# A change to a kernel

A Trainium2 kernel in raw Bass. Each change is traced through the code before it is run; then its result is given, and at the end why.

## The inputs

From the reference program:

~~~python
kernel_name = 'mk_flamingo_gated_d1_seqx_r4_8d9d30'
~~~

The reference program's inputs, by name, type and shape:

~~~text
x: float32 [2, 1024, 256]
ctx_1024: float32 [2, 77, 256]
mask_BxS_ff1: float32 [2, 1024]
mask_BxS2_ik0: int32 [2, 77]
g_xattn: float32 [1]
g_ffn: float32 [1]
L0_xattn_Ws: float32 [256, 256]
L0_xattn_W: float32 [256, 256]
L0_xattn_w: float32 [256, 1]
L0_xattn_b: float32 [1, 256]
L0_xattn_Wcw: float32 [1, 256]
L0_xattn_bcw: float32 [1]
L0_xattn_Wcb: float32 [1, 256]
L0_xattn_bcb: float32 [1]
L0_ffn_router_w: float32 [8, 256]
L0_ffn_w1: float32 [8, 1024, 256]
L0_ffn_w2: float32 [8, 256, 1024]
~~~

## The kernel

This version passes the check below.

~~~python
from contextlib import ExitStack
import concourse.bass as bass
from concourse import mybir
ALU = mybir.AluOpType
ACT = mybir.ActivationFunctionType
AX = mybir.AxisListType
F32 = mybir.dt.float32
I32 = mybir.dt.int32
U32 = mybir.dt.uint32
P = 128
B, S, D, T = 2, 1024, 256, 77
E, H = 8, 1024
DC, HC = D // P, H // P
NTOK = B * S
QT = 512
NQ, TPQ = NTOK // QT, QT // P
CG = 4
RS = -(-T // CG)
TP = RS * CG
NBLK = RS * DC
HB = 4
NEG = 1e30
FILL = -3e38
EPS = 1e-5
TABLES = (5, 6, 6)
BASE = (0, 5, 11, 17)
SURE = 17
def worst_case():
    lost = {0}
    for n, q, base in zip(TABLES, (1, 2, 3), BASE):
        after = set()
        for w in lost:
            left = 2 * QT * q - P * base + w
            for f in range(max(0, -(-(left - E * (P - 1)) // P)), left // P + 1):
                short = n - f
                if short <= 0:
                    after.add(w)
                elif q == len(TABLES):
                    raise AssertionError("a partial tile in the last early table")
                else:
                    least = -(-short * (left - P * f) // E)
                    after |= set(range(w, w + max(0, P * short - least) + 1))
        lost = after
    return SURE + max((2 * NTOK - P * SURE + w + E * (P - 1)) // P for w in lost)
NT = worst_case()
NT_LAST = NT - SURE
TABLES = TABLES + (NT_LAST,)
CAP = NTOK + P
PADROW = E * CAP
NROWS = PADROW + P
META = 1 + E
ROW = D + META
P_LINKS = 1
FIRST_Q, FIRST_K = 1, 22
def in_register(eng, value):
    return value if isinstance(value, int) else eng.to_reg(value)
class Link:
    def __init__(self, eng, sem, base):
        self.eng, self.sem, self.base, self.n = eng, sem, base, 0
    def __call__(self, ins, first=None):
        self.n += 1
        ins.then_inc(self.sem, 1)
        value = self.base + self.n
        if first:
            value = in_register(self.eng, value)
            self.eng.wait_ge(*first)
        self.eng.wait_ge(self.sem, value)
def flamingo_moe(nc, x, ctxT, mask, columns, scalars, Ws, W, router, w1, w2, out):
    with ExitStack() as ctx:
        def sb(name, shape, dt=F32):
            return ctx.enter_context(nc.sbuf_tensor(name, shape, dt))
        def sem(name):
            return ctx.enter_context(nc.semaphore(name))
        w1_st = sb("w1_st", [P, 2, DC, H])
        w2_sb = sb("w2_sb", [P, E, HC, D])
        featT = sb("featT", [P, DC, NQ, QT])
        hbuf = sb("hbuf", [P, HB, CG, QT])
        x_res = sb("x_res", [P, TPQ, D])
        x2T = sb("x2T", [P, DC, QT])
        rows = sb("rows", [P, TPQ, ROW])
        W_sb = sb("W_sb", [P, DC, D])
        sc = sb("sc", [P, TPQ, TP])
        tmp = sb("tmp", [P, 2, TPQ, TP])
        rhoT = tmp[:].rearrange("p a t c -> p (a t c)")[:, 0:QT]
        ident = sb("ident", [P, P])
        before = sb("before", [P, P])
        ones = sb("ones", [P, P])
        wpad = sb("wpad", [P, DC, 64])
        txtb = sb("txtb", [P, DC, B, TP])
        cwb = sb("cwb", [P, B, 2, TP])
        mneg = sb("mneg", [P, B, TP])
        cols = sb("cols", [P, 4, DC])
        rT = sb("rT", [P, DC, E])
        gs = sb("gs", [P, 4])
        tg = sb("tg", [P, 2])
        negh = sb("negh", [P, TPQ])
        stats = sb("stats", [P, TPQ, 6])
        mv = sb("mv", [P, NTOK // P, 2])
        var = sb("var", [P, TPQ])
        rstd = sb("rstd", [P, NTOK // P])
        stats2 = sb("stats2", [P, TPQ, 6])
        mv2 = sb("mv2", [P, TPQ, 2])
        var2 = sb("var2", [P, TPQ])
        rstd2 = sb("rstd2", [P, TPQ])
        mx = sb("mx", [P, TPQ])
        den = sb("den", [P, TPQ])
        ws = sb("ws", [P, 2, TPQ])
        wt = sb("wt", [P, 2, TPQ])
        ab = sb("ab", [P, 3, TPQ])
        lg = sb("lg", [P, TPQ, E])
        top = sb("top", [P, TPQ, E])
        topi = sb("topi", [P, TPQ, E], U32)
        topf = sb("topf", [P, TPQ, 2])
        pick = sb("pick", [P, 3, TPQ, E])
        dl = sb("dl", [P, TPQ, E])
        zs = sb("zs", [P, TPQ])
        cum = sb("cum", [P, TPQ + 1, E])
        pos = sb("pos", [P, TPQ, E])
        sel = tmp[:].rearrange("p a t c -> p (a t c)")[:, 0:2 * TPQ * E].rearrange(
            "p (a t e) -> p a t e", a=2, t=TPQ)
        slotf = sb("slotf", [P, 2, TPQ])
        slot = sb("slot", [P, 2, TPQ], I32)
        region = sb("region", [P, E])
        tokid = sb("tokid", [P, NTOK // P], I32)
        iota8 = sb("iota8", [P, E])
        iotan = sb("iotan", [P, NT_LAST])
        iota16 = sb("iota16", [P, 2 * E])
        left = sb("left", [P, E])
        full_i = sb("full_i", [P, E], I32)
        full = sb("full", [P, E])
        key = sb("key", [P, E])
        beats = sb("beats", [P, E, E])
        first = sb("first", [P, 2 * E])
        end = sb("end", [P, 2 * E])
        length = sb("length", [P, 2 * E])
        taken = sb("taken", [P, 2 * E])
        grain = sb("grain", [P, 2 * E])
        start = sb("start", [P, E])
        shift = sb("shift", [P, E])
        place_at = sb("place_at", [P, 2 * E])
        worked = sb("worked", [P, E])
        owns = sb("owns", [P, 2, NT_LAST, 2 * E])
        what = sb("what", [P, 2, NT_LAST, 2 * E])
        tabf = sb("tabf", [P, 2, NT_LAST])
        tab_e = sb("tab_e", [P, NT], I32)
        tab_r = sb("tab_r", [P, NT], I32)
        tab_o = sb("tab_o", [P, NT, E])
        pad_r = sb("pad_r", [P, E], I32)
        pad = sb("pad", [P, ROW])
        xs = sb("xs", [P, 2, ROW])
        xsT = sb("xsT", [P, DC, P])
        meta = sb("meta", [P, 4, 2])
        gates = sb("gates", [P, 2, E])
        hgT = sb("hgT", [P, 2, HC, P])
        y_sb = sb("y_sb", [P, 2, D])
        xp = hgT[:, 1].rearrange("p c d -> p (c d)").rearrange("p (t d) -> p t d", t=TPQ)
        xnT = hgT[:, 0].rearrange("p c d -> p (c d)").rearrange("p (c k) -> p c k", c=DC)
        Ws_sb = x2T[:].rearrange("p c k -> p (c k)")[:, 0:DC * D].rearrange("p (c d) -> p c d", c=DC)
        ctx_sb = x2T[:].rearrange("p c k -> p (c k)")[:, DC * D:DC * (D + B * TP)].rearrange("p (c t) -> p c t", c=DC)
        wrep = x_res[:].rearrange("p t d -> p (t d)")[:, 0:2 * DC * P].rearrange("p (k c m) -> p k c m", k=2, c=DC)
        mask_i = sc[:, 0:B, :].bitcast(I32)
        xn = rows[:, :, 0:D]
        scratch = nc.dram_tensor("row_scratch", [NROWS, ROW], F32, kind="Internal").ap()
        def bank(name, n=1):
            return ctx.enter_context(nc.psum_tensor(name, [P, n * 512], F32))
        rho = [bank("rho0"), bank("rho1")]
        misc = [bank("misc0"), bank("misc1")]
        h_ps = bank("h_ps", 2)
        xsT_bank = bank("xsT_bank")
        y_bank = bank("y_bank")
        y_ps = y_bank[:, 0:D]
        xsT_ps = xsT_bank[:, 0:D]
        consts_in = sem("consts_in")
        x_in = sem("x_in")
        text_in = sem("text_in")
        W_in = sem("W_in")
        w_in = sem("w_in")
        fill_in = sem("fill_in")
        pads_in = sem("pads_in")
        pool_const = sem("pool_const")
        dve_const = sem("dve_const")
        gate_t = sem("gate_t")
        setup_ps = sem("setup_ps")
        setup_sb = sem("setup_sb")
        p_link = sem("p_link")
        mv_ok = sem("mv_ok")
        s_link = sem("s_link")
        r_link = sem("r_link")
        padrow_ok = sem("padrow_ok")
        var1_ok = sem("var1_ok")
        rstd1_ok = sem("rstd1_ok")
        xn_ok = sem("xn_ok")
        xnT_ps_ok = sem("xnT_ps_ok")
        xnT_sb_ok = sem("xnT_sb_ok")
        feat_ps_ok = sem("feat_ps_ok")
        feat_sb_ok = sem("feat_sb_ok")
        sum_ok = sem("sum_ok")
        h_ok = sem("h_ok")
        h_used = sem("h_used")
        rhoT_ok = sem("rhoT_ok")
        rho_ps_ok = sem("rho_ps_ok")
        shifted_ok = sem("shifted_ok")
        exp_ok = sem("exp_ok")
        ws_ok = sem("ws_ok")
        wt_ok = sem("wt_ok")
        xres_in = sem("xres_in")
        x1_ok = sem("x1_ok")
        x1_out = sem("x1_out")
        rstd2_ok = sem("rstd2_ok")
        x2_ok = sem("x2_ok")
        x2T_ps_ok = sem("x2T_ps_ok")
        x2T_sb_ok = sem("x2T_sb_ok")
        lg_ps_ok = sem("lg_ps_ok")
        pick_ok = sem("pick_ok")
        rexp_ok = sem("rexp_ok")
        count_ps_ok = sem("count_ps_ok")
        rows_ok = sem("rows_ok")
        scattered = sem("scattered")
        table_ok = sem("table_ok")
        xs_in = [sem("xs_in0"), sem("xs_in1")]
        w1_in = [sem("w1_in0"), sem("w1_in1")]
        xsT_ps_ok = sem("xsT_ps_ok")
        xsT_ok = sem("xsT_ok")
        h_ps_ok = sem("h_ps_ok")
        hg_ok = sem("hg_ok")
        meta_ok = sem("meta_ok")
        y_ps_ok = sem("y_ps_ok")
        y_ok = sem("y_ok")
        added = sem("added")
        N_CONST = 4
        POOL_CONSTS = 11
        DVE_CONSTS = 5
        x_rows = x.rearrange("b s d -> (b s) d").rearrange("(t p) d -> p t d", p=P)
        out_rows = out.rearrange("(t p) d -> p t d", p=P)
        PE_P = {13 * k + d: (k + 1, s) for k in range(NQ - 1)
                for d, s in ((1, "turn"), (4, "project0"), (6, "project1"))}
        DVE_P = {13 * k + d: (k + 1, s) for k in range(NQ - 1)
                 for d, s in ((0, "stats"), (3, "norm"), (6, "turned"), (9, "projected0"), (11, "projected1"))}
        PE_S = {4: "turn_x2", 5: "logits", 7: "count"}
        ACT_S = {(1, 2): "exp", (2, 3): "tanh", (8, 1): "exp_router"}
        DVE_S = {3: ("scores_out",), 4: ("mask",), 5: ("gates",), 6: ("x1", "stats"), 8: ("x2",), 9: ("x2T",),
                 10: ("top2",), 11: ("place",), 14: ("ranks",), 16: ("table",)}
        UP = tuple(62 + 8 * i for i in range(5)) + tuple(106 + 8 * i for i in range(7))
        EARLY = len(UP)
        TURN = (59,) + tuple(u + 3 for u in UP[:4]) + tuple(u - 5 for u in UP[5:]) + (UP[-1] + 3,)
        DOWN = tuple(u + 12 for u in UP[:4]) + (102,) + tuple(u + 12 for u in UP[5:])
        GELU = tuple(u + 6 for u in UP)
        XOUT = tuple(t + 5 for t in TURN)
        YOUT = tuple(d + 7 for d in DOWN)
        LAST = NQ * NBLK
        PE_TILE = {}
        for name, places in (("up0", UP), ("up1", tuple(u + 2 for u in UP)), ("turn", TURN),
                             ("down0", DOWN), ("down1", tuple(d + 2 for d in DOWN))):
            for i, g in enumerate(places):
                if g < LAST:
                    PE_TILE.setdefault(g, []).append((name, i))
        ACT_TILE = {g: i for i, g in enumerate(GELU) if g < LAST}
        DVE_TILE = {}
        for name, places in (("x", XOUT), ("y", YOUT)):
            for i, g in enumerate(places):
                if g < LAST:
                    DVE_TILE.setdefault(g, []).append((name, i))
        assert sum(len(v) for v in PE_TILE.values()) == 5 * EARLY + 1 - 3
        assert len(ACT_TILE) == EARLY - 1 and sum(len(v) for v in DVE_TILE.values()) == 2 * EARLY + 1 - 3
        DIRECT0 = range(0, NBLK, 3)
        def summed(q, k):
            n = CG if k // DC < RS - 1 else T - CG * (RS - 1)
            if q == 0:
                return n, n - (1 if n == CG and k in DIRECT0 else 0)
            return n, n - (3 if k < 7 else 1 if k < 13 else 0)
        QUADS = (NT - 1 - (SURE + 1)) // 4
        LOOP_END = SURE + 1 + 4 * QUADS
        block = ctx.enter_context(nc.Block())
        @block.sync
        def _(sp):
            sp.dma_start(xp, x_rows[:, 0:TPQ, :]).then_inc(x_in, 16)
            sp.dma_start(Ws_sb, Ws.rearrange("(c p) e -> p c e", p=P)).then_inc(text_in, 16)
            sp.dma_start(ctx_sb.rearrange("p c (b t) -> p (c b) t", b=B)[:, :, 0:T], ctxT).then_inc(text_in, 16)
            sp.dma_start(cols[:], columns).then_inc(consts_in, 16)
            sp.dma_start(W_sb[:], W.rearrange("(c p) e -> p c e", p=P)).then_inc(W_in, 16)
            sp.dma_start(mask_i[:, :, 0:T], mask.partition_broadcast(P)).then_inc(consts_in, 16)
            sp.dma_start(gs[:], scalars.partition_broadcast(P)).then_inc(consts_in, 16)
            sp.dma_start(rT[:], router).then_inc(consts_in, 16)
            for q in range(1, NQ):
                sp.wait_ge(xn_ok, q)
                sp.dma_start(xp, x_rows[:, TPQ * q:TPQ * (q + 1), :]).then_inc(x_in, 16)
            for e in range(E):
                sp.dma_start(w2_sb[:, e], w2[:, e]).then_inc(w_in, 16)
            sp.wait_ge(pool_const, POOL_CONSTS)
            sp.dma_start(scratch[PADROW:NROWS, :], pad[:]).then_inc(fill_in, 16)
            def res_load(q):
                if q == 0:
                    sp.wait_ge(setup_ps, 4)
                else:
                    sp.wait_ge(x1_out, 16 * q)
                    sp.wait_ge(x2_ok, q)
                sp.dma_start(x_res[:], x_rows[:, TPQ * q:TPQ * (q + 1), :]).then_inc(xres_in, 16)
            def x1_store(q):
                sp.wait_ge(x1_ok, q + 1)
                sp.dma_start(out_rows[:, TPQ * q:TPQ * (q + 1), :], x_res[:]).then_inc(x1_out, 16)
            def pads(nth):
                sp.wait_ge(padrow_ok, nth + 1)
                for e in range(E):
                    r = sp.value_load(pad_r[0:1, e:e + 1], min_val=0, max_val=NROWS - P)
                    sp.dma_start(scratch[bass.ds(r, P), :], pad[:]).then_inc(pads_in, 16)
            def settled(q, padded):
                sp.wait_ge(table_ok, q + 1)
                sp.wait_ge(pads_in, 16 * E * padded)
                sp.wait_ge(scattered, 16 * 2 * TPQ * (q + 1))
                sp.wait_ge(x1_out, 16 * (q + 1))
            def xs_load(i, par):
                if not (isinstance(i, int) and i < 2):
                    sp.wait_ge(meta_ok, 2 * i - 2)
                r = sp.value_load(tab_r[0:1, bass.ds(i, 1)], min_val=0, max_val=NROWS - P)
                sp.dma_start(xs[:, par, :], scratch[bass.ds(r, P), :]).then_inc(xs_in[par], 16)
                e = sp.value_load(tab_e[0:1, bass.ds(i, 1)], min_val=0, max_val=E - 1)
                if not (isinstance(i, int) and i < 2):
                    sp.wait_ge(hg_ok, i - 1)
                sp.dma_start(w1_st[:, par], w1[:, bass.ds(e, 1)].rearrange("p o c m -> p (o c) m")).then_inc(w1_in[par], 16)
            res_load(0)
            x1_store(0)
            res_load(1)
            pads(0)
            sp.wait_ge(fill_in, 16)
            settled(0, 1)
            for i in range(0, 5):
                xs_load(i, i % 2)
            x1_store(1)
            res_load(2)
            pads(1)
            settled(1, 2)
            for i in range(5, 9):
                xs_load(i, i % 2)
            x1_store(2)
            res_load(3)
            for i in range(9, 11):
                xs_load(i, i % 2)
            settled(2, 2)
            for i in range(11, 15):
                xs_load(i, i % 2)
            x1_store(3)
            for i in range(15, 17):
                xs_load(i, i % 2)
            pads(2)
            settled(3, 3)
            xs_load(SURE, SURE % 2)
            with sp.Fori(0, QUADS) as n:
                for u in range(1, 5):
                    xs_load(SURE + u + 4 * n, (SURE + u) % 2)
            for i in range(LOOP_END, NT):
                xs_load(i, i % 2)
        @block.gpsimd
        def _(pool):
            g = nc.gpsimd
            g.memset(negh[:], -0.5).then_inc(pool_const, 1)
            g.memset(ident[:], 0.0).then_inc(pool_const, 1)
            g.memset(ones[:], 1.0).then_inc(pool_const, 1)
            pool.wait_ge(pool_const, 3)
            g.affine_select(out=ident[:], in_=ident[:], compare_op=ALU.not_equal, fill=1.0, base=0,
                            pattern=[[-1, P]], channel_multiplier=1).then_inc(pool_const, 1)
            g.affine_select(out=before[:], in_=ones[:], compare_op=ALU.is_gt, fill=0.0, base=0,
                            pattern=[[1, P]], channel_multiplier=-1).then_inc(pool_const, 1)
            g.iota(tokid[:], pattern=[[P, NTOK // P]], base=0, channel_multiplier=1).then_inc(pool_const, 1)
            g.iota(iota8[:], pattern=[[1, E]], base=0, channel_multiplier=0,
                   allow_small_or_imprecise_dtypes=True).then_inc(pool_const, 1)
            g.iota(iotan[:], pattern=[[1, NT_LAST]], base=0, channel_multiplier=0,
                   allow_small_or_imprecise_dtypes=True).then_inc(pool_const, 1)
            g.memset(pad[:], 0.0).then_inc(pool_const, 1)
            g.iota(iota16[:], pattern=[[0, 2], [1, E]], base=0, channel_multiplier=0,
                   allow_small_or_imprecise_dtypes=True).then_inc(pool_const, 1)
            pool.wait_ge(pool_const, 9)
            g.iota(pad[:, D:D + 1].bitcast(I32), pattern=[[0, 1]], base=NTOK,
                   channel_multiplier=1).then_inc(pool_const, 1)
            pool.wait_ge(pool_const, POOL_CONSTS)
            pool.dma_start(out[NTOK:NTOK + P, :], pad[:, 0:D]).then_inc(added, 16)
            for q in range(NQ):
                pool.wait_ge(var1_ok, q + 1)
                g.tensor_tensor(rstd[:, TPQ * q:TPQ * (q + 1)], var[:], negh[:], ALU.pow).then_inc(rstd1_ok, 1)
            def root(q):
                pool.wait_ge(x1_ok, q + 1)
                g.tensor_tensor(rstd2[:], var2[:], negh[:], ALU.pow).then_inc(rstd2_ok, 1)
            def scatter(q):
                pool.wait_ge(pool_const, POOL_CONSTS)
                if q in (1, 2):
                    for i in (BASE[q] - 2, BASE[q] - 1):
                        pool.wait_ge(xs_in[i % 2], 16 * (i // 2 + 1))
                pool.wait_ge(rows_ok, q + 1)
                for t in range(TPQ):
                    for k in range(2):
                        g.indirect_dma_start(
                            out=scratch, out_offset=bass.IndirectOffsetOnAxis(ap=slot[:, k, t:t + 1], axis=0),
                            in_=rows[:, t, :], in_offset=None).then_inc(scattered, 16)
            def add(i, slot4):
                y_count, add_count = in_register(pool, i + 1), in_register(pool, 16 * (i + 1))
                pool.wait_ge(pool_const, POOL_CONSTS)
                pool.wait_ge(y_ok, y_count)
                pool.wait_ge(added, add_count)
                g.indirect_dma_start(
                    out=out, out_offset=bass.IndirectOffsetOnAxis(ap=meta[:, slot4, 0:1].bitcast(I32), axis=0),
                    in_=y_sb[:, slot4 % 2, :], in_offset=None, compute_op=ALU.add).then_inc(added, 16)
            root(0)
            scatter(0)
            root(1)
            add(0, 0)
            add(1, 1)
            scatter(1)
            for i in range(2, 5):
                add(i, i % 4)
            root(2)
            add(5, 1)
            scatter(2)
            for i in range(6, 11):
                add(i, i % 4)
            root(3)
            add(11, 3)
            add(12, 0)
            scatter(3)
            for i in range(13, SURE + 1):
                add(i, i % 4)
            with pool.Fori(0, QUADS) as n:
                for u in range(1, 5):
                    add(SURE + u + 4 * n, (SURE + u) % 4)
            for i in range(LOOP_END, NT):
                add(i, i % 4)
            pool.wait_ge(added, 16 * (NT + 1))
        @block.scalar
        def _(act):
            s = nc.scalar
            act.wait_ge(consts_in, 16 * N_CONST)
            s.activation(tg[:], gs[:, 0:2], ACT.Tanh).then_inc(gate_t, 1)
            def tanh_block(q, k, bb):
                act.wait_ge(sum_ok, NBLK * q + k + 1)
                n, m = summed(q, k)
                r, c = k // DC, k % DC
                at = 0
                if m:
                    h = hbuf[:, k % HB, 0:m, :]
                    ins = s.activation(h, h, ACT.Tanh)
                    if m == n:
                        ins.then_inc(h_ok, 1)
                    if q and (k, at) in ACT_S:
                        settle(ACT_S[k, at], q - 1)
                for j in range(m, n):
                    ins = s.activation(hbuf[:, k % HB, j, :], featT[:, c, q, :],
                                       ACT.Tanh, bias=txtb[:, c, bb, CG * r + j:CG * r + j + 1])
                    at += 1
                    if j == n - 1:
                        ins.then_inc(h_ok, 1)
                    if q and (k, at) in ACT_S:
                        settle(ACT_S[k, at], q - 1)
            def settle(step, q):
                if step == "exp":
                    act.wait_ge(shifted_ok, q + 1)
                    s.activation(sc[:], sc[:], ACT.Exp).then_inc(exp_ok, 1)
                elif step == "tanh":
                    act.wait_ge(ws_ok, q + 1)
                    s.activation(wt[:], ws[:], ACT.Tanh).then_inc(wt_ok, 1)
                elif step == "exp_router":
                    act.wait_ge(pick_ok, q + 1)
                    s.activation(dl[:], dl[:], ACT.Exp).then_inc(rexp_ok, 1)
            def gelu(i, par):
                act.wait_ge(h_ps_ok, i + 1)
                if not (isinstance(i, int) and i < 2):
                    act.wait_ge(y_ps_ok, i - 1)
                s.activation(hgT[:, par].rearrange("p c k -> p (c k)"), h_ps[:], ACT.Gelu).then_inc(hg_ok, 1)
            for q in range(NQ):
                for k in range(NBLK):
                    tanh_block(q, k, q // 2)
                    if NBLK * q + k in ACT_TILE:
                        i = ACT_TILE[NBLK * q + k]
                        gelu(i, i % 2)
            gelu(11, 1)
            settle("exp", NQ - 1)
            gelu(12, 0)
            settle("tanh", NQ - 1)
            gelu(13, 1)
            gelu(14, 0)
            settle("exp_router", NQ - 1)
            for i in range(15, SURE + 1):
                gelu(i, i % 2)
            with act.Fori(0, QUADS) as n:
                for u in range(1, 5):
                    gelu(SURE + u + 4 * n, (SURE + u) % 2)
            for i in range(LOOP_END, NT):
                gelu(i, i % 2)
        @block.tensor
        def _(pe):
            t = nc.tensor
            pe.wait_ge(text_in, 16 * 2)
            pe.wait_ge(dve_const, 2)
            for e in range(DC):
                for c in range(DC):
                    ins = t.matmul(misc[0][:, e * B * TP:(e + 1) * B * TP], Ws_sb[:, c, e * P:(e + 1) * P],
                                   ctx_sb[:, c, :], start=(c == 0), stop=(c == DC - 1))
                ins.then_inc(setup_ps, 1)
            def gate_projections():
                pe.wait_ge(dve_const, DVE_CONSTS)
                for k in range(2):
                    for c in range(DC):
                        ins = t.matmul(h_ps[:, k * B * TP:(k + 1) * B * TP], wrep[:, k, c, :],
                                       ctx_sb[:, c, :], start=(c == 0), stop=(c == DC - 1))
                    ins.then_inc(setup_ps, 1)
            def prepare(step, q):
                if step == "turn":
                    pe.wait_ge(xn_ok, q + 1)
                    for c in range(DC):
                        if q:
                            pe.wait_ge(feat_sb_ok, DC * (q - 1) + c + 1)
                        for n in range(TPQ):
                            ins = t.transpose(misc[c][:, n * P:(n + 1) * P], xn[:, n, c * P:(c + 1) * P], ident[:])
                        ins.then_inc(xnT_ps_ok, 1)
                else:
                    if q == 0:
                        pe.wait_ge(W_in, 16)
                    e = int(step[-1])
                    pe.wait_ge(xnT_sb_ok, DC * (q + 1))
                    for c in range(DC):
                        ins = t.matmul(misc[e][:], W_sb[:, c, e * P:(e + 1) * P], xnT[:, c, :],
                                       start=(c == 0), stop=(c == DC - 1))
                    ins.then_inc(feat_ps_ok, 1)
            def rho_block(q, k):
                r, c = k // DC, k % DC
                pe.wait_ge(h_ok, NBLK * q + k + 1)
                n = CG if r < RS - 1 else T - CG * (RS - 1)
                for j in range(n):
                    last = r == RS - 1 or (r == RS - 2 and j >= T - CG * (RS - 1))
                    ins = t.matmul(rho[q % 2][32 * j:32 * j + 32, :], wpad[:, c, 31 - r:63 - r], hbuf[:, k % HB, j, :],
                                   start=(k == 0), stop=(last and c == DC - 1), skip_group_check=True)
                ins.then_inc(h_used, 1)
            def settle(step, q):
                if step == "turn_scores":
                    pe.wait_ge(rhoT_ok, q + 1)
                    for n in range(TPQ):
                        ins = t.transpose(misc[0][:, n * P:(n + 1) * P], rhoT[:, n * P:(n + 1) * P], ident[:])
                    ins.then_inc(rho_ps_ok, 1)
                elif step == "turn_x2":
                    pe.wait_ge(x2_ok, q + 1)
                    for c in range(DC):
                        for n in range(TPQ):
                            ins = t.transpose(misc[c][:, n * P:(n + 1) * P], rows[:, n, c * P:(c + 1) * P], ident[:])
                        ins.then_inc(x2T_ps_ok, 1)
                elif step == "logits":
                    pe.wait_ge(x2T_sb_ok, DC * (q + 1))
                    for n in range(TPQ):
                        for c in range(DC):
                            ins = t.matmul(misc[0][:, n * E:(n + 1) * E], x2T[:, c, n * P:(n + 1) * P],
                                           rT[:, c, :], start=(c == 0), stop=(c == DC - 1))
                    ins.then_inc(lg_ps_ok, 1)
                elif step == "count":
                    pe.wait_ge(pick_ok, q + 1)
                    m = pick[:, 2].rearrange("p t e -> p (t e)")
                    t.matmul(misc[1][:, 0:TPQ * E], before[:], m, start=True, stop=True)
                    t.matmul(misc[1][:, TPQ * E:2 * TPQ * E], ones[:], m, start=True,
                             stop=True).then_inc(count_ps_ok, 1)
            def turn_x(i, par, count):
                pe.wait_ge(xs_in[par], 16 * count)
                if not (isinstance(i, int) and i == 0):
                    pe.wait_ge(xsT_ok, i)
                for c in range(DC):
                    ins = t.transpose(xsT_ps[:, c * P:(c + 1) * P], xs[:, par, c * P:(c + 1) * P], ident[:])
                ins.then_inc(xsT_ps_ok, 1)
            def up(i, par, count, half):
                if half == 0:
                    pe.wait_ge(w1_in[par], 16 * count)
                    pe.wait_ge(xsT_ok, i + 1)
                    if not (isinstance(i, int) and i == 0):
                        pe.wait_ge(hg_ok, i)
                for k in range(HC // 2 * half, HC // 2 * (half + 1)):
                    for c in range(DC):
                        ins = t.matmul(h_ps[:, k * P:(k + 1) * P],
                                       w1_st[:, par, c, k * P:(k + 1) * P], xsT[:, c, :],
                                       start=(c == 0), stop=(c == DC - 1))
                if half == 1:
                    ins.then_inc(h_ps_ok, 1)
            def down(i, par, half, e):
                if half == 0:
                    pe.wait_ge(hg_ok, i + 1)
                    if not (isinstance(i, int) and i == 0):
                        pe.wait_ge(y_ok, i)
                for c in range(HC // 2 * half, HC // 2 * (half + 1)):
                    ins = t.matmul(y_ps, hgT[:, par, c, :], w2_sb[:, bass.ds(e, 1), c, :],
                                   start=(c == 0), stop=(c == HC - 1))
                if half == 1:
                    ins.then_inc(y_ps_ok, 1)
            def expert(i):
                return pe.value_load(tab_e[0:1, bass.ds(i, 1)], min_val=0, max_val=E - 1)
            def quarter(q):
                e = None
                if q:
                    settle("turn_scores", q - 1)
                for k in range(NBLK):
                    todo = PE_TILE.get(NBLK * q + k, ())
                    for name, i in todo:
                        if name == "down0":
                            e = expert(i)
                        elif name == "down1" and e is None:
                            e = expert(i)
                    rho_block(q, k)
                    if q == 0 and k in PE_P:
                        prepare(PE_P[k][1], PE_P[k][0])
                    if q and k in PE_S:
                        settle(PE_S[k], q - 1)
                    for name, i in todo:
                        if name == "turn":
                            turn_x(i, i % 2, i // 2 + 1)
                        elif name in ("up0", "up1"):
                            up(i, i % 2, i // 2 + 1, int(name[-1]))
                        else:
                            down(i, i % 2, int(name[-1]), e)
            def step(i, slot4, count, following, early=lambda: None, halfway=lambda: None, late=lambda: None,
                     behind=lambda: None):
                par = slot4 % 2
                e = expert(i - 1)
                up(i, par, count, 0)
                early()
                up(i, par, count, 1)
                if following:
                    turn_x(i + 1, 1 - par, count + par)
                halfway()
                down(i - 1, 1 - par, 0, e)
                late()
                down(i - 1, 1 - par, 1, e)
                behind()
            pe.wait_ge(setup_sb, DC)
            prepare("turn", 0)
            prepare("project0", 0)
            prepare("project1", 0)
            gate_projections()
            quarter(0)
            pe.wait_ge(feat_sb_ok, DC * NQ)
            pe.wait_ge(w_in, 16 * E)
            for q in range(1, NQ):
                quarter(q)
            e = expert(10)
            down(10, 0, 1, e)
            settle("turn_scores", NQ - 1)
            step(12, 0, 7, True)
            step(13, 1, 7, True, behind=lambda: settle("turn_x2", NQ - 1))
            step(14, 2, 8, True, early=lambda: settle("logits", NQ - 1), late=lambda: settle("count", NQ - 1))
            for i in range(15, SURE + 1):
                step(i, i % 4, i // 2 + 1, True)
            with pe.Fori(0, QUADS) as n:
                for u in range(1, 5):
                    step(SURE + u + 4 * n, (SURE + u) % 4, 2 * n + (SURE + u) // 2 + 1, True)
            for i in range(LOOP_END, NT):
                step(i, i % 4, i // 2 + 1, i < NT - 1)
            e = expert(NT - 1)
            down(NT - 1, (NT - 1) % 2, 0, e)
            down(NT - 1, (NT - 1) % 2, 1, e)
        @block.vector
        def _(dve):
            v = nc.vector
            loaded = (consts_in, 16 * N_CONST)
            v.memset(wpad[:], 0.0).then_inc(dve_const, 1)
            ctx4 = ctx_sb.rearrange("p c (b t) -> p (c b) t", b=B)
            v.memset(ctx4[:, :, T:TP], 0.0).then_inc(dve_const, 1)
            v.memset(mneg[:, :, T:TP], FILL).then_inc(dve_const, 1)
            def constants():
                dve.wait_ge(consts_in, 16 * N_CONST)
                dve.wait_ge(dve_const, 1)
                for c in range(DC):
                    v.tensor_copy(wpad[:, c, 31:32], cols[:, 0, c:c + 1])
                v.tensor_scalar(mneg[:, :, 0:T], mask_i[:, :, 0:T], 1.0, NEG, ALU.subtract,
                                ALU.mult).then_inc(dve_const, 1)
                dve.wait_ge(pool_const, POOL_CONSTS)
                for k in range(2):
                    for c in range(DC):
                        ins = v.tensor_scalar(wrep[:, k, c, :], ones[:], cols[:, 2 + k, c:c + 1], None, ALU.mult)
                ins.then_inc(dve_const, 1)
                v.tensor_scalar(region[:], iota8[:], float(CAP), None, ALU.mult)
                v.memset(cum[:, 0, :], 0.0)
                v.memset(worked[:], 0.0)
                v.memset(grain[:, 0:E], float(P))
                dve.wait_ge(setup_ps, DC)
                for e in range(DC):
                    v.tensor_scalar(txtb[:, e].rearrange("p b t -> p (b t)"),
                                    misc[0][:, e * B * TP:(e + 1) * B * TP], cols[:, 1, e:e + 1], None,
                                    ALU.add).then_inc(setup_sb, 1)
            def gate_projections():
                dve.wait_ge(setup_ps, DC + 2)
                for k in range(2):
                    v.tensor_copy(cwb[:, :, k, :], h_ps[:, k * B * TP:(k + 1) * B * TP]
                                  .rearrange("p (b t) -> p b t", b=B)).then_inc(setup_sb, 1)
            def prepare(step, q):
                link = Link(dve, p_link, P_LINKS * q)
                if step == "stats":
                    dve.wait_ge(x_in, 16 * (q + 1))
                    for n in range(TPQ):
                        ins = v.bn_stats(stats[:, n, :], xp[:, n, :])
                    link(ins)
                    for n in range(TPQ):
                        ins = v.bn_aggr(mv[:, TPQ * q + n, :], stats[:, n, :])
                    ins.then_inc(mv_ok, 1)
                    dve.wait_ge(mv_ok, q + 1)
                    v.tensor_scalar(var[:], mv[:, TPQ * q:TPQ * (q + 1), 1], EPS, None, ALU.add).then_inc(var1_ok, 1)
                elif step == "norm":
                    dve.wait_ge(rstd1_ok, q + 1)
                    for n in range(TPQ):
                        m = TPQ * q + n
                        ins = v.tensor_scalar(xn[:, n, :], xp[:, n, :], mv[:, m, 0:1], rstd[:, m:m + 1],
                                              ALU.subtract, ALU.mult)
                    ins.then_inc(xn_ok, 1)
                elif step == "turned":
                    for c in range(DC):
                        dve.wait_ge(xnT_ps_ok, DC * q + c + 1)
                        v.tensor_copy(xnT[:, c, :], misc[c][:]).then_inc(xnT_sb_ok, 1)
                else:
                    e = int(step[-1])
                    dve.wait_ge(feat_ps_ok, DC * q + e + 1)
                    v.tensor_copy(featT[:, e, q, :], misc[e][:]).then_inc(feat_sb_ok, 1)
            def sum_block(q, k, bb):
                r, c = k // DC, k % DC
                if NBLK * q + k >= HB:
                    dve.wait_ge(h_used, NBLK * q + k + 1 - HB)
                for j in range(summed(q, k)[1]):
                    ins = v.tensor_scalar(hbuf[:, k % HB, j:j + 1, :], featT[:, c, q:q + 1, :],
                                          txtb[:, c, bb, CG * r + j:CG * r + j + 1], None, ALU.add)
                ins.then_inc(sum_ok, 1)
            link = Link(dve, s_link, 0)
            tlink = Link(dve, r_link, 0)
            def settle(step, q, bb):
                def wide(a, n, axis=2):
                    shape = list(a.shape)
                    shape.insert(axis, n)
                    return a.unsqueeze(axis).to_broadcast(shape)
                if step == "scores_out":
                    dve.wait_ge(h_used, NBLK * (q + 1))
                    v.tensor_copy(rhoT, rho[q % 2][:]).then_inc(rhoT_ok, 1)
                elif step == "mask":
                    dve.wait_ge(rho_ps_ok, q + 1)
                    scores = misc[0][:].rearrange("p (n j r) -> p n r j", n=TPQ, j=CG)[:, :, 0:RS, :]
                    m = wide(mneg[:, bb if isinstance(bb, int) else bass.ds(bb, 1), :].rearrange(
                        "p (r j) -> p r j" if isinstance(bb, int) else "p o (r j) -> p (o r) j", j=CG), TPQ, 1)
                    link(v.tensor_tensor(sc[:].rearrange("p n (r j) -> p n r j", j=CG), scores, m, ALU.add))
                    link(v.tensor_reduce(mx[:], sc[:], AX.X, ALU.max))
                    v.tensor_tensor(sc[:], sc[:], wide(mx[:], TP), ALU.subtract).then_inc(shifted_ok, 1)
                elif step == "gates":
                    dve.wait_ge(exp_ok, q + 1)
                    v.tensor_reduce(den[:], sc[:], AX.X, ALU.add)
                    for k in range(2):
                        cw = cwb[:, bb, k, :] if isinstance(bb, int) else cwb[:, bass.ds(bb, 1), k, :].rearrange(
                            "p o t -> p (o t)")
                        ins = v.tensor_tensor(tmp[:, k], sc[:], wide(cw, TPQ, 1), ALU.mult)
                    link(ins)
                    v.reciprocal(den[:], den[:])
                    link(v.tensor_reduce(ws[:], tmp[:], AX.X, ALU.add))
                    link(v.tensor_tensor(ws[:], ws[:], wide(den[:], 2, 1), ALU.mult))
                    v.tensor_tensor(ws[:], ws[:], wide(gs[:, 2:4], TPQ), ALU.add).then_inc(ws_ok, 1)
                elif step == "x1":
                    dve.wait_ge(wt_ok, q + 1)
                    dve.wait_ge(gate_t, 1)
                    dve.wait_ge(xres_in, 16 * (q + 1))
                    link(v.tensor_scalar(wt[:], wt[:], tg[:, 0:1], None, ALU.mult))
                    link(v.tensor_tensor(ab[:, 0, :], wt[:, 0, :], rstd[:, bass.ds(TPQ * q, TPQ)], ALU.mult))
                    v.tensor_scalar(ab[:, 1, :], ab[:, 0, :], 1.0, None, ALU.add)
                    link(v.tensor_tensor(ab[:, 2, :], ab[:, 0, :], mv[:, bass.ds(TPQ * q, TPQ), 0], ALU.mult))
                    link(v.tensor_tensor(ab[:, 2, :], wt[:, 1, :], ab[:, 2, :], ALU.subtract))
                    for n in range(TPQ):
                        ins = v.tensor_scalar(x_res[:, n, :], x_res[:, n, :], ab[:, 1, n:n + 1], ab[:, 2, n:n + 1],
                                              ALU.mult, ALU.add)
                    link(ins, loaded)
                elif step == "stats":
                    for n in range(TPQ):
                        ins = v.bn_stats(stats2[:, n, :], x_res[:, n, :])
                    link(ins, loaded)
                    for n in range(TPQ):
                        ins = v.bn_aggr(mv2[:, n, :], stats2[:, n, :])
                    link(ins)
                    v.tensor_scalar(var2[:], mv2[:, :, 1], EPS, None, ALU.add).then_inc(x1_ok, 1)
                elif step == "x2":
                    dve.wait_ge(rstd2_ok, q + 1)
                    if q:
                        dve.wait_ge(scattered, 16 * 2 * TPQ * q)
                    for n in range(TPQ):
                        ins = v.tensor_scalar(rows[:, n, 0:D], x_res[:, n, :], mv2[:, n, 0:1], rstd2[:, n:n + 1],
                                              ALU.subtract, ALU.mult)
                    ins.then_inc(x2_ok, 1)
                elif step == "x2T":
                    for c in range(DC):
                        dve.wait_ge(x2T_ps_ok, DC * q + c + 1)
                        v.tensor_copy(x2T[:, c, :], misc[c][:]).then_inc(x2T_sb_ok, 1)
                elif step == "top2":
                    dve.wait_ge(lg_ps_ok, q + 1)
                    link(v.tensor_copy(lg[:].rearrange("p t e -> p (t e)"), misc[0][:, 0:TPQ * E]), loaded)
                    for n in range(TPQ):
                        ins = v.max(top[:, n, :], lg[:, n, :])
                    link(ins, loaded)
                    for n in range(TPQ):
                        ins = v.max_index(topi[:, n, :], top[:, n, :], lg[:, n, :])
                    link(ins)
                    link(v.tensor_copy(topf[:], topi[:, :, 0:2]))
                    for k in range(2):
                        ins = v.tensor_tensor(pick[:, k], wide(iota8[:], TPQ, 1), wide(topf[:, :, k], E), ALU.is_equal)
                    link(ins)
                    v.tensor_tensor(dl[:], lg[:], wide(top[:, :, 0], E), ALU.subtract)
                    v.tensor_tensor(pick[:, 2], pick[:, 0], pick[:, 1], ALU.add).then_inc(pick_ok, 1)
                elif step == "place":
                    dve.wait_ge(rexp_ok, q + 1)
                    dve.wait_ge(pick_ok, q + 1)
                    link(v.tensor_reduce(zs[:], dl[:], AX.X, ALU.add))
                    v.reciprocal(zs[:], zs[:])
                    link(v.tensor_tensor(dl[:], dl[:], pick[:, 2], ALU.mult))
                    v.scalar_tensor_tensor(rows[:, :, D + 1:ROW], dl[:], tg[:, 1:2], wide(zs[:], E),
                                           ALU.mult, ALU.mult)
                    v.tensor_copy(rows[:, :, D].bitcast(I32), tokid[:, bass.ds(TPQ * q, TPQ)])
                    dve.wait_ge(count_ps_ok, q + 1)
                    for n in range(TPQ):
                        link(v.tensor_tensor(cum[:, n + 1, :], cum[:, n, :],
                                             misc[1][:, (TPQ + n) * E:(TPQ + n + 1) * E], ALU.add))
                    link(v.tensor_tensor(pos[:], cum[:, 0:TPQ, :], misc[1][:, 0:TPQ * E]
                                         .rearrange("p (t e) -> p t e", e=E), ALU.add))
                    link(v.tensor_tensor(pos[:], pos[:], wide(region[:], TPQ, 1), ALU.add))
                    v.tensor_copy(cum[:, 0, :], cum[:, TPQ, :])
                    for k in range(2):
                        ins = v.tensor_tensor(sel[:, k], pos[:], pick[:, k], ALU.mult)
                    link(ins)
                    link(v.tensor_reduce(slotf[:], sel, AX.X, ALU.add))
                    v.tensor_copy(slot[:], slotf[:]).then_inc(rows_ok, 1)
                    dve.wait_ge(rows_ok, q + 1)
                    if q != 2:
                        v.tensor_tensor(pad_r[:], region[:], cum[:, 0, :], ALU.add).then_inc(padrow_ok, 1)
                elif step == "ranks":
                    ranks(q)
                elif step == "table":
                    table(q)
            def ranks(q):
                tlink(v.tensor_tensor(left[:], cum[:, 0, :], worked[:], ALU.subtract))
                tlink(v.tensor_scalar(full_i[:], left[:], 1.0 / P, -0.498046875, ALU.mult, ALU.add))
                tlink(v.tensor_copy(full[:], full_i[:]))
                v.scalar_tensor_tensor(grain[:, E:2 * E], full[:], -float(P), left[:], ALU.mult, ALU.add)
                tlink(v.tensor_tensor_scan(end[:, 0:E], ones[:, 0:E], full[:], 0.0, ALU.mult, ALU.add))
                v.tensor_tensor(first[:, 0:E], end[:, 0:E], full[:], ALU.subtract)
                tlink(v.scalar_tensor_tensor(key[:], grain[:, E:2 * E], float(E), iota8[:], ALU.mult, ALU.subtract))
                tlink(v.tensor_tensor(beats[:], key[:].unsqueeze(1).to_broadcast([P, E, E]),
                                      key[:].unsqueeze(2).to_broadcast([P, E, E]), ALU.is_gt))
                v.scalar_tensor_tensor(start[:], worked[:], -float(PADROW), region[:], ALU.add, ALU.add)
                tlink(v.tensor_reduce(first[:, E:2 * E], beats[:], AX.X, ALU.add))
                tlink(v.tensor_scalar(first[:, E:2 * E], first[:, E:2 * E], end[:, E - 1:E], None, ALU.add))
                v.tensor_scalar(end[:, E:2 * E], first[:, E:2 * E], 1.0, None, ALU.add)
                v.scalar_tensor_tensor(place_at[:, 0:E], first[:, 0:E], -float(P), start[:], ALU.mult, ALU.add)
                tlink(v.tensor_tensor(shift[:], full[:], first[:, E:2 * E], ALU.subtract))
                tlink(v.scalar_tensor_tensor(place_at[:, E:2 * E], shift[:], float(P), start[:], ALU.mult, ALU.add))
            def table(q):
                n, at = TABLES[q], BASE[q]
                whole = [P, n, 2 * E]
                tile_no = iotan[:, 0:n].unsqueeze(2).to_broadcast(whole)
                v.tensor_tensor(owns[:, 0, 0:n, :], first[:].unsqueeze(1).to_broadcast(whole), tile_no, ALU.is_le)
                tlink(v.tensor_tensor(owns[:, 1, 0:n, :], end[:].unsqueeze(1).to_broadcast(whole), tile_no, ALU.is_le))
                v.scalar_tensor_tensor(what[:, 0, 0:n, :], tile_no, float(P),
                                       place_at[:].unsqueeze(1).to_broadcast(whole), ALU.mult, ALU.add)
                tlink(v.tensor_tensor(owns[:, 0, 0:n, :], owns[:, 0, 0:n, :], owns[:, 1, 0:n, :], ALU.subtract))
                v.tensor_tensor(what[:, 0, 0:n, :], what[:, 0, 0:n, :], owns[:, 0, 0:n, :], ALU.mult)
                v.tensor_tensor(tab_o[:, at:at + n, :], owns[:, 0, 0:n, 0:E], owns[:, 0, 0:n, E:2 * E], ALU.add)
                tlink(v.tensor_tensor(what[:, 1, 0:n, :], owns[:, 0, 0:n, :],
                                      iota16[:].unsqueeze(1).to_broadcast(whole), ALU.mult))
                tlink(v.tensor_reduce(tabf[:, :, 0:n], what[:, :, 0:n, :], AX.X, ALU.add))
                v.tensor_scalar(tab_r[:, at:at + n], tabf[:, 0, 0:n], float(PADROW), None, ALU.add)
                v.tensor_copy(tab_e[:, at:at + n], tabf[:, 1, 0:n]).then_inc(table_ok, 1)
                if q < NQ - 1:
                    v.tensor_tensor(length[:], end[:], first[:], ALU.subtract)
                    tlink(v.tensor_scalar(taken[:], first[:], -1.0, float(n), ALU.mult, ALU.add))
                    tlink(v.scalar_tensor_tensor(taken[:], taken[:], 0.0, length[:], ALU.max, ALU.min))
                    tlink(v.tensor_tensor(taken[:], taken[:], grain[:], ALU.mult))
                    tlink(v.tensor_tensor(worked[:], worked[:], taken[:, 0:E], ALU.add))
                    tlink(v.tensor_tensor(worked[:], worked[:], taken[:, E:2 * E], ALU.add))
            def x_out(i, slot4):
                dve.wait_ge(xsT_ps_ok, i + 1)
                v.tensor_copy(xsT[:].rearrange("p c k -> p (c k)"), xsT_ps).then_inc(xsT_ok, 1)
                if not (isinstance(i, int) and i < 4):
                    dve.wait_ge(added, 16 * (i - 2))
                v.tensor_copy(meta[:, slot4, 0:1], xs[:, slot4 % 2, D:D + 1])
                v.tensor_tensor(gates[:, slot4 % 2], xs[:, slot4 % 2, D + 1:ROW],
                                tab_o[:, bass.ds(i, 1), :].rearrange("p o e -> p (o e)"), ALU.mult).then_inc(meta_ok, 1)
                dve.wait_ge(meta_ok, 2 * i + 1)
                v.tensor_reduce(meta[:, slot4, 1:2], gates[:, slot4 % 2], AX.X, ALU.add).then_inc(meta_ok, 1)
            def y_out(i, slot4):
                dve.wait_ge(y_ps_ok, i + 1)
                dve.wait_ge(meta_ok, 2 * i + 2)
                if not (isinstance(i, int) and i < 2):
                    dve.wait_ge(added, 16 * i)
                v.tensor_scalar(y_sb[:, slot4 % 2, :], y_ps, meta[:, slot4, 1:2], None, ALU.mult).then_inc(y_ok, 1)
            def quarter(q):
                for k in range(NBLK):
                    if q and k in DVE_S:
                        for step in DVE_S[k]:
                            settle(step, q - 1, (q - 1) // 2)
                    for name, i in DVE_TILE.get(NBLK * q + k, ()):
                        if name == "x":
                            x_out(i, i % 4)
                        else:
                            y_out(i, i % 4)
                    sum_block(q, k, q // 2)
                    if q == 0:
                        if k == 0:
                            prepare("projected1", 0)
                            dve.wait_ge(feat_sb_ok, DC)
                        if k == 4:
                            gate_projections()
                        if k in DVE_P:
                            prepare(DVE_P[k][1], DVE_P[k][0])
            prepare("stats", 0)
            constants()
            prepare("norm", 0)
            prepare("turned", 0)
            prepare("projected0", 0)
            dve.wait_ge(setup_sb, DC)
            dve.wait_ge(feat_sb_ok, 1)
            quarter(0)
            dve.wait_ge(feat_sb_ok, DC * NQ)
            for q in range(1, NQ):
                quarter(q)
            x_out(12, 0)
            settle("scores_out", 3, 1)
            y_out(10, 2)
            settle("mask", 3, 1)
            settle("gates", 3, 1)
            x_out(13, 1)
            settle("x1", 3, 1)
            settle("stats", 3, 1)
            y_out(11, 3)
            x_out(14, 2)
            settle("x2", 3, 1)
            y_out(12, 0)
            settle("x2T", 3, 1)
            settle("top2", 3, 1)
            x_out(15, 3)
            settle("place", 3, 1)
            y_out(13, 1)
            settle("ranks", 3, 1)
            settle("table", 3, 1)
            x_out(16, 0)
            y_out(14, 2)
            x_out(17, 1)
            y_out(15, 3)
            x_out(18, 2)
            y_out(16, 0)
            with dve.Fori(0, QUADS) as n:
                for u in range(1, 5):
                    x_out(SURE + 1 + u + 4 * n, (SURE + 1 + u) % 4)
                    y_out(SURE - 1 + u + 4 * n, (SURE - 1 + u) % 4)
            for i in range(LOOP_END, NT):
                if i < NT - 1:
                    x_out(i + 1, (i + 1) % 4)
                y_out(i - 1, (i - 1) % 4)
            y_out(NT - 1, (NT - 1) % 4)
def kernel(**inputs):
    import numpy as np
    import concourse.bacc as bacc
    from concourse.bass_utils import run_bass_kernel_spmd
    a = {k: np.ascontiguousarray(v) for k, v in inputs.items()}
    def column(v):
        return v.reshape(DC, P).T
    laid = {
        "x": a["x"],
        "ctxT": a["ctx_1024"].transpose(2, 0, 1).reshape(DC, P, B, T).transpose(1, 0, 2, 3).reshape(P, DC * B, T),
        "mask": a["mask_BxS2_ik0"],
        "columns": np.stack([column(a["L0_xattn_" + n]) for n in ("w", "b", "Wcw", "Wcb")], axis=1),
        "scalars": np.concatenate([a["g_xattn"], a["g_ffn"], a["L0_xattn_bcw"], a["L0_xattn_bcb"]]),
        "Ws": a["L0_xattn_Ws"], "W": a["L0_xattn_W"],
        "router": a["L0_ffn_router_w"].T.reshape(DC, P, E).transpose(1, 0, 2),
        "w1": a["L0_ffn_w1"].transpose(2, 0, 1).reshape(DC, P, E, H).transpose(1, 2, 0, 3),
        "w2": a["L0_ffn_w2"].transpose(2, 0, 1).reshape(HC, P, E, D).transpose(1, 2, 0, 3),
    }
    nc = bacc.Bacc("TRN2", target_bir_lowering=False, num_devices=1, dynamic_dma_scratch_size=8192)
    arrays, args = {}, []
    for name, v in laid.items():
        v = np.ascontiguousarray(v)
        arrays["in_" + name] = v
        args.append(nc.dram_tensor("in_" + name, v.shape, mybir.dt.from_np(v.dtype), kind="ExternalInput").ap())
    out = nc.dram_tensor("out_0", (NTOK + P, D), F32, kind="ExternalOutput").ap()
    flamingo_moe(nc, *args, out)
    r = run_bass_kernel_spmd(nc, [arrays], core_ids=[0])
    return r.results[0]["out_0"][:NTOK].reshape(B, S, D)
~~~

## The check

Each version is built for the chip and then run in the instruction-level simulator with its race detector on. The run must end, and the outputs must be finite and agree with the reference within bounds. A version can fail by a data race, a semaphore race, a deadlock, NaN or inf, wrong values, a read of memory that it has not written, or a refusal by the build. The simulator fills memory that was never written with NaN and refuses most reads of bytes that still belong to an earlier tile.

## Change 1, to the kernel above

~~~diff
--- before.py
+++ after.py
@@ -237,7 +237,7 @@
         DVE_P = {13 * k + d: (k + 1, s) for k in range(NQ - 1)
                  for d, s in ((0, "stats"), (3, "norm"), (6, "turned"), (9, "projected0"), (11, "projected1"))}
         PE_S = {4: "turn_x2", 5: "logits", 7: "count"}
-        ACT_S = {(1, 2): "exp", (2, 3): "tanh", (8, 1): "exp_router"}
+        ACT_S = {(2, 0): "exp", (4, 0): "tanh", (11, 0): "exp_router"}
         DVE_S = {3: ("scores_out",), 4: ("mask",), 5: ("gates",), 6: ("x1", "stats"), 8: ("x2",), 9: ("x2T",),
                  10: ("top2",), 11: ("place",), 14: ("ranks",), 16: ("table",)}
         UP = tuple(62 + 8 * i for i in range(5)) + tuple(106 + 8 * i for i in range(7))
@@ -267,7 +267,7 @@
             n = CG if k // DC < RS - 1 else T - CG * (RS - 1)
             if q == 0:
                 return n, n - (1 if n == CG and k in DIRECT0 else 0)
-            return n, n - (3 if k < 7 else 1 if k < 13 else 0)
+            return n, n - (1 if k < 27 else 0)
         QUADS = (NT - 1 - (SURE + 1)) // 4
         LOOP_END = SURE + 1 + 4 * QUADS
         block = ctx.enter_context(nc.Block())
~~~

### Trace

1. The diff by hunk.
 - Hunk 1: `ACT_S` becomes `{(2, 0): "exp", (4, 0): "tanh", (11, 0): "exp_router"}`. It moves the three ScalarE steps within `tanh_block`, touching `sc`, `ws`/`wt`, `dl` and `shifted_ok`, `exp_ok`, `ws_ok`, `wt_ok`, `pick_ok`, `rexp_ok`.
 - Hunk 2: `summed(q, k)` for q > 0 returns m = n-1 for k < 27, else m = n. It alters which `hbuf` rows VectorE sums and which ScalarE writes directly from `featT` with a `txtb` bias.

2. Constants: T = 77, CG = 4, so RS = 20, TP = 80, NBLK = 40. n is 4 for k < 38, and 1 for k = 38, 39.

3. Hunk 2: can m be 0, leaving `ins` unbound in `sum_block` or `sum_ok` short? For k < 27, n = 4 and m = 3. For k = 27..37, m = 4. For k = 38, 39, m = n = 1. Every block has m ≥ 1, so `ins.then_inc(sum_ok, 1)` fires once per block. `h_ok` also fires once: from the direct activation at j = 3 when m = 3, else by `if m == n`.

4. Hunk 2: is the directly written row free? ScalarE begins a block with `act.wait_ge(sum_ok, NBLK * q + k + 1)`, and VectorE reaches that increment only after `dve.wait_ge(h_used, NBLK * q + k + 1 - HB)`. The slot k % 4 has therefore been read by TensorE. The direct row j = 3 and the merged rows 0:3 are disjoint. `featT` for q ≥ 1 was complete before `quarter(1)` by `dve.wait_ge(feat_sb_ok, DC * NQ)`, which precedes those `sum_ok` increments. No race arises here.

5. Hunk 1: does each key fire exactly once? At k = 2, 4, 11, m is 3, so the `if m:` branch tests (k, 0). The loop then raises `at` to 1, and (k, 1) is no key. Each step runs once, after the merged activation and before the direct one that gives `h_ok`.

6. "exp" at (2, 0), quarter q = 1. ScalarE waits `sum_ok` ≥ 43, then `shifted_ok` ≥ 1. VectorE issues sum blocks 0, 1, 2, needing `h_used` 37, 38, 39 from quarter 0. At k = 3, "scores_out" waits `h_used` 40, also quarter 0. TensorE's opening "turn_scores" then gives `rho_ps_ok`, and "mask" at k = 4 gives `shifted_ok`. None of these needs ScalarE block 2. The chain advances.

7. "tanh" at (4, 0). ScalarE waits `sum_ok` ≥ 45, from sum block 4, which needs `h_used` 41. TensorE gets that from `h_ok` 41, block 0, already finished. VectorE at k = 5 runs "gates", waiting `exp_ok`, given in step 6, and increments `ws_ok`. "x1" at k = 6 waits `wt_ok`. In between, sum block 5 needs `h_used` 42, from finished block 1. ScalarE reaches (4, 0) without anything VectorE does at k = 6, so this closes too.

8. "exp_router" at (11, 0): can ScalarE reach it before VectorE needs its result? ScalarE block 11 opens with `act.wait_ge(sum_ok, NBLK * q + k + 1)`, that is 40 + 11 + 1 = 52 for q = 1. Only then come the merged tanh and `settle("exp_router", 0)`, whose activation on `dl` increments `rexp_ok`.

9. VectorE's side: `DVE_S` has `11: ("place",)`, and in `quarter` the loop `for step in DVE_S[k]` precedes `sum_block(q, k, q // 2)`. "place" begins with `dve.wait_ge(rexp_ok, q + 1)`, here with settle's q = 0, so `rexp_ok` ≥ 1. At that point sum blocks 0..10 of quarter 1 have been issued, so `sum_ok` stands at 40 + 11 = 51. The 52nd increment comes from sum block 11, behind that wait on the same in-order queue.

10. Could another increment break the circle? `sum_ok` is incremented only in `sum_block`. `rexp_ok` is incremented only in the ScalarE "exp_router" branch, and the other call, `settle("exp_router", NQ - 1)`, comes after all quarters. Formerly key (8, 1) put that exponential in block 8, whose `sum_ok` 49 precedes "place"; it then waited on `pick_ok` from k = 10. The new place is too late: ScalarE waits for 52 while VectorE waits for 1.

11. Do tiles intervene? `TURN` starts at 59 and `UP` at 62, so no tile work occurs at global block 51, and quarter 1 is stuck there on any schedule.

12. Weighing: hunk 2 and the two earlier moves are consistent. The router exponential forms a certain cycle between ScalarE and VectorE in quarter 1, block 11, and TensorE then starves on `h_ok`. No race or wrong value was found ahead of it. The forecast is a deadlock.

Verdict before the run: it deadlocks (chance of passing: 2 in 100).

### Result

The version deadlocked.

~~~text
DeadlockException: Deadlock detected!
simulate(): machine quiescent with 52 timeline(s) still parked — deadlock:
  core 0 I-1258: parked on SemWait { wait: SyncWait { sync_type: semaphore, id: 144, ant_name: Some("rows_ok"), wait_mode: sem_ge_imm, wait_value: Some(1), wait_reg: None }, receive_overhead_ns: 8 }
  core 0 I-1674: parked on SemWait { wait: SyncWait { sync_type: semaphore, id: 124, ant_name: Some("sum_ok"), wait_mode: sem_ge_imm, wait_value: Some(52), wait_reg: None }, receive_overhead_ns: 8 }
[cut]
~~~

## Trying a fix

Steps 8 to 10 of the trace found this fault. Instruction I-1674, parked on `sum_ok` at 52, matches ScalarE opening block 11 of quarter 1. I-1258, on `rows_ok` at 1, is the Pool's `scatter(0)`, starved because "place" never finishes. The rest of the message is cut.

~~~diff
--- before.py
+++ after.py
@@ -238,5 +238,5 @@
                  for d, s in ((0, "stats"), (3, "norm"), (6, "turned"), (9, "projected0"), (11, "projected1"))}
         PE_S = {4: "turn_x2", 5: "logits", 7: "count"}
-        ACT_S = {(2, 0): "exp", (4, 0): "tanh", (11, 0): "exp_router"}
+        ACT_S = {(2, 0): "exp", (4, 0): "tanh", (10, 0): "exp_router"}
         DVE_S = {3: ("scores_out",), 4: ("mask",), 5: ("gates",), 6: ("x1", "stats"), 8: ("x2",), 9: ("x2T",),
                  10: ("top2",), 11: ("place",), 14: ("ranks",), 16: ("table",)}
~~~

Block 10 needs `sum_ok` 51, which VectorE gives after "top2" and before "place", so `pick_ok` and then `rexp_ok` arrive in turn. At k = 10, m is 3, so key (10, 0) fires once. The risk lies in quarter 3, where `gelu(7, 1)` now precedes the step; its `up1` at block 124 needs only `x2_ok` from VectorE's k = 8, so no circle forms. Hidden faults in later quarters remain possible but unlikely. Chance of passing: 93 in 100.

The patched version passed the check.

The pass confirms that moving the exponential to block 10 removes the circle. It proves neither hunk alone, and the patched version was not run on a chip. The forecast's "needs only `x2_ok`" is false: TensorE's block 124 also waits for `h_ok` 125, and before it stand `rhoT_ok` and the `up0` waits `w1_in`, `xsT_ok` and `hg_ok`. The patch cures the fault, adds no wait, and gives up one block of the exponential's move.

## Why change 1 failed

An engine may wait inside a block only for what the other engine issues before its own wait for the result. "place" stands at k = 11 in `DVE_S`, ahead of sum block 11, so the exponential has to run in a ScalarE block of at most 10. The old key `(8, 1)` kept to that.

The Trainium skill's page "PSUM — Partial Sum Buffer" calls the ScalarE and VectorE queues strict FIFO, so a chip would hang as well (not run).

The trace in hindsight. The forecast was right. Steps 8 and 9 decided it: 52 needed, 51 given. Step 10 rightly excluded another source of `sum_ok` or `rexp_ok`. The message confirms the 52 and the quarter. The recount agrees elsewhere: `sum_ok` 43, 45 and 49, `h_used` 37 to 39, 41 and 42, and m of 3, 4 and 1. The patched version keeps `(2, 0)`, `(4, 0)` and the `k < 27` split, and its pass agrees with what steps 3 to 7 concluded for these lines together.

To carry over. When a step moves to a later block of one engine, compare the semaphore value that block waits for on entry with what the consuming engine has already issued before its own wait for the step; here 52 against 51.
